# A change to a kernel

A Trainium2 kernel in raw Bass. Each change is traced through the code before it is run; then its result is given, and at the end why.

## The inputs

The reference program's inputs, by name, type and shape:

~~~text
x: float32 [8, 512, 256]
ctx_1024: float32 [8, 1024, 256]
L0_attn_Wkv: float32 [256, 2048]
L0_attn_bkv: float32 [2048]
L0_attn_Wq: float32 [256, 1024]
L0_attn_bq: float32 [1024]
L0_attn_Wp: float32 [1024, 256]
L0_attn_bp: float32 [256]
L0_xattn_cos: float32 [1024, 32]
L0_xattn_sin: float32 [1024, 32]
L0_xattn_ln_lat_g: float32 [256]
L0_xattn_ln_lat_b: float32 [256]
L0_xattn_ln_ctx_g: float32 [256]
L0_xattn_ln_ctx_b: float32 [256]
L0_xattn_Wq: float32 [256, 1024]
L0_xattn_Wkv: float32 [256, 2048]
L0_xattn_Wo: float32 [1024, 256]
L0_xattn_bo: float32 [256]
L0_ffn_Wr: float32 [256, 8]
L0_ffn_rb: float32 [8]
L0_ffn_W1: float32 [8, 256, 512]
L0_ffn_W2: float32 [8, 512, 256]
L0_ffn_W3: float32 [8, 256, 512]
L0_ffn_Ws1: float32 [256, 512]
L0_ffn_Ws2: float32 [512, 256]
L0_ffn_Ws3: float32 [256, 512]
~~~

## The kernel

This version passes the check below. Parts that the changes do not touch are left out, as marked.

~~~python
import math
from contextlib import ExitStack
import concourse.bass as bass
from concourse import mybir
P = 128
F32 = mybir.dt.float32
F32R = mybir.dt.float32r
BF16 = mybir.dt.bfloat16
U32 = mybir.dt.uint32
ALU = mybir.AluOpType
ACT = mybir.ActivationFunctionType
AX = mybir.AxisListType
EPS = 1e-5
S, B, D = 8, 512, 256
H, HD = 16, 64
INNER = H * HD
CTX = 1024
SCALE = float(HD) ** -0.5
CLIP = 11.0
E, FF = 8, 512
KD = D // P
PAIRS = H // 2
# ... lines 23 to 25 left out
class Slots:
    def __init__(self, order, weight=None, silent=()):
        self.at, self.uses, self.fills, self.fill_at = {}, {}, {}, {}
        for key, slot in order:
# ... lines 30 to 35 left out
    def slot(self, key):
        return self.at[key][0]
    def filled(self, key, i):
        return i * self.fills[self.slot(key)] + (self.fill_at[key] + 1)
    def free(self, key, i):
        slot, k = self.at[key]
        w = self.weight.get(slot, 1)
        return i * (self.uses[slot] * w) + k * w
    def drained(self, key, i):
        slot, k = self.at[key]
        w = self.weight.get(slot, 1)
        return i * (self.uses[slot] * w) + (k + 1) * w
# ... lines 48 to 50 left out
def load_weights(sp, views, raw, loaded):
    for n, view in enumerate(views):
        sp.dma_start(raw[:, n, :].rearrange("p (a n) -> p a n", a=view.shape[1]), view).then_inc(loaded[n], 16)
class Weights:
    def __init__(self, nc, ctx, name, raw, loaded, parts):
        self.raw, self.loaded, self.parts = raw, loaded, parts
        self.hi_done = ctx.enter_context(nc.semaphore(f"{name}_hi_done"))
        self.lo_done = ctx.enter_context(nc.semaphore(f"{name}_lo_done"))
    def split_hi(self, act, n):
        act.wait_ge(self.loaded[n], 16)
        act.activation(self.parts[n][0][:, :], self.raw[:, n, :], ACT.Copy).then_inc(self.hi_done, 1)
    def split_lo(self, dve, n):
        hi, lo = self.parts[n]
# ... lines 64 to 67 left out
def self_attention(nc, x, Wkv, bkv, Wq, bq, Wp, bp, x1_dram, ident, raw, loaded, load_next, clear):
    CH, TT, BI = 8, 4, 16
    BIG = 1e30
    with ExitStack() as ctx:
        def sb(name, shape, dt=F32):
            return ctx.enter_context(nc.sbuf_tensor(name, shape, dt))
        def sem(name):
            return ctx.enter_context(nc.semaphore(name))
# ... lines 76 to 78 left out
        wp = [sb(f"a_wp_{n}", [P, PAIRS * D], F32R) for n in "hl"]
# ... lines 80 to 82 left out
        bq_sb = sb("a_bq", [P, PAIRS])
        bk_sb = sb("a_bk", [P, PAIRS])
# ... lines 85 to 87 left out
        xt = sb("a_xt", [P, 2, TT, D])
        xT = [sb(f"a_xT_{n}", [P, KD, TT * P], F32R) for n in "hl"]
        QT = sb("a_QT", [P, PAIRS, TT * P])
        KT = sb("a_KT", [P, PAIRS, TT * P])
# ... lines 92 to 98 left out
        OT = [sb(f"a_OT_{n}", [P, PAIRS, P], F32R) for n in "hl"]
        y = sb("a_y", [P, 2, D])
        st = sb("a_st", [P, 6])
        mv = sb("a_mv", [P, 2])
        ve = sb("a_ve", [P, 1])
        rs = sb("a_rs", [P, 1])
        x1t = sb("a_x1t", [P, 2, TT, D])
# ... lines 106 to 121 stand in the diff
        consts = sem("a_consts")
        consts_in = sem("a_consts_in")
        x_in = [sem(f"a_x_in{k}") for k in range(2)]
        xh = sem("a_xh")
        xl = sem("a_xl")
        exped = sem("a_exped")
        probs = sem("a_probs")
        back = sem("a_back")
        spread = sem("a_spread")
        masked = sem("a_masked")
        oth = sem("a_oth")
        otl = sem("a_otl")
        biased = sem("a_biased")
        var_ready = sem("a_var_ready")
        rstd_ready = sem("a_rstd_ready")
        x1_ready = sem("a_x1_ready")
        stats_taken = sem("a_stats_taken")
        stored = [sem(f"a_stored{k}") for k in range(2)]
        dchain = sem("a_dchain")
        def wait_filled(eng, key, c):
            eng.wait_ge(filled[slots.slot(key)], slots.filled(key, c))
        def wait_free(eng, key, c):
            eng.wait_ge(drained[slots.slot(key)], slots.free(key, c))
        def bank(key):
            return ps[:, slots.slot(key), :]
        with nc.Block() as block:
            @block.sync
            def _(sp):
                def load(half, c):
                    for s in range(S):
                        src = x[s].rearrange("(c t b) d -> c b t d", t=TT, b=BI)[bass.ds(c, 1)]
                        sp.dma_start(xt[BI * s:BI * s + BI, half], src.rearrange("c b t d -> (c b) t d")
                                     ).then_inc(x_in[half], 16)
                def store(half, c):
                    for s in range(S):
                        dst = x1_dram[s].rearrange("(c t b) d -> c b t d", t=TT, b=BI)[bass.ds(c, 1)]
                        sp.dma_start(dst.rearrange("c b t d -> (c b) t d"), x1t[BI * s:BI * s + BI, half]
                                     ).then_inc(stored[half], 16)
# ... lines 160 to 179 left out
                for half in range(2):
                    sp.wait_ge(stored[half], 16 * S * (CH // 2))
                sp.wait_ge(x_in[0], 16 * S * (CH // 2 + 1))
            @block.gpsimd
            def _(pool):
# ... lines 185 to 200 left out
                with pool.Fori(0, CH // 2) as i:
                    for half in range(2):
                        c = 2 * i + half
                        wait_filled(pool, ("x", 1), c)
                        for t in range(TT):
                            pool.tensor_tensor(xt[:, half, t], xt[:, half, t], bp_sb[:, :], ALU.add
# ... lines 207 to 219 left out
            def fill(key, mm):
                mm.then_inc(filled[slots.slot(key)], 1)
            def turn_x(pe, c, half, loads):
                pe.wait_ge(x_in[half], loads * (16 * S))
                for k in range(KD):
                    key = ("x", k)
                    wait_free(pe, key, c)
                    for t in range(TT):
                        mm = pe.transpose(bank(key)[:, t * P:(t + 1) * P], xt[:, half, t, k * P:(k + 1) * P], ident[:, :])
                    fill(key, mm)
            def project(pe, c, n):
                key = ("proj", n)
                wait_free(pe, key, c)
                if n == 0:
                    pe.wait_ge(xl, (c + 1) * KD)
                if n in (0, 8):
                    pe.wait_ge(weights.lo_done, 3 if n else 1)
                if n < 16:
                    w = wk if n < 8 else wq
                    col = (n % 8) * P
                    terms = [t for k in range(KD) for t in three_terms(
                        w[0][:, k * INNER + col:k * INNER + col + P], w[1][:, k * INNER + col:k * INNER + col + P],
                        xT[0][:, k, :], xT[1][:, k, :])]
                else:
                    t, h2 = (n - 16) // 2, (n - 16) % 2
                    cols = [slice(k * INNER + h2 * 512, k * INNER + h2 * 512 + 512) for k in range(KD)]
                    terms = [u for k in range(KD) for u in three_terms(
                        xT[0][:, k, t * P:(t + 1) * P], xT[1][:, k, t * P:(t + 1) * P],
                        wv[0][:, cols[k]], wv[1][:, cols[k]])]
                for a, (lhsT, rhs) in enumerate(terms):
# ... lines 250 to 257 stand in the diff
                            mm = pe.matmul(bank(key)[:, a * P:(a + 1) * P], KT[own, pair, t * P:(t + 1) * P],
                                           QT[own, pair, t * P:(t + 1) * P], start=False, stop=True,
                                           skip_group_check=True)
                            if a == 3:
                                fill(key, mm)
            def turn_scores(pe, c, t):
                key = ("ct", t)
                wait_free(pe, key, c)
                last = ("s", t, S_PARTS - 1)
                pe.wait_ge(drained[slots.slot(last)], slots.drained(last, c))
                fill(key, pe.transpose(bank(key)[:, 0:P], Sc[:, t % 2].rearrange("p h s -> p (h s)"), ident[:, :]))
            def turn_probs(pe, c, t):
                key = ("cp", t)
                wait_free(pe, key, c)
# ... lines 272 to 287 stand in the diff
                after = c + 1
                for t in range(TT):
                    if t + 2 < TT:
                        scores(pe, c, t + 2, (0, 1))
                    elif t == 2:
                        turn_x(pe, after, 1 - half, i + 1 + half)
                    else:
                        project(pe, after, 2)
# ... lines 296 to 306 left out
                    if t + 1 < TT:
                        turn_probs(pe, c, t + 1)
                    if t + 2 < TT:
                        scores(pe, c, t + 2, (2, 3))
                    elif t == 2:
                        project(pe, after, 0)
                        project(pe, after, 1)
                    else:
                        for n in range(3, EARLY):
                            project(pe, after, n)
                    key = ("y", t)
                    wait_free(pe, key, c)
                    pe.wait_ge(otl, (c * TT + t) * 2 + 2)
                    if t == 0:
                        pe.wait_ge(weights.lo_done, 4)
                    a = 0
                    for pair in range(PAIRS):
                        for lhsT, rhs in three_terms(OT[0][:, pair, :], OT[1][:, pair, :],
                                                     wp[0][:, pair * D:(pair + 1) * D], wp[1][:, pair * D:(pair + 1) * D]):
                            mm = pe.matmul(bank(key)[:, 0:D], lhsT, rhs, start=(a == 0), stop=(a == 3 * PAIRS - 1))
                            a += 1
                    fill(key, mm)
                    if t + 2 < TT:
                        turn_scores(pe, c, t + 2)
            @block.tensor
            def _(pe):
                turn_x(pe, 0, 0, 1)
                for n in range(EARLY):
                    project(pe, 0, n)
                with pe.Fori(0, CH // 2) as i:
                    for half in range(2):
                        chunk(pe, i, 2 * i + half, half)
            @block.scalar
            def _(act):
# ... lines 341 to 351 left out
                with act.Fori(0, CH) as c:
                    def exps(t):
                        act.wait_ge(drained[slots.slot(("ct", t))], slots.drained(("ct", t), c))
                        act.activation(Sm[:, t % 2, :], Sm[:, t % 2, :], ACT.Exp, scale=SCALE).then_inc(exped, 1)
                    def probs_back(t):
                        key = ("cp", t)
# ... lines 358 to 361 left out
                        act.sem_inc(drained[slots.slot(key)], 1)
                    def mask(t, q):
                        key = ("s", t, q)
                        wait_free(act, key, c)
                        act.activation(bank(key).rearrange("p (a b) -> p a b", b=P),
                                       mneg[:, :].unsqueeze(1).broadcast_to([P, 4, P]), ACT.Copy).then_inc(masked, 1)
                    for n in range(8, 16):
# ... lines 369 to 383 stand in the diff
                        if t == 2:
                            x_hi(c + 1)
                        for k in range(2):
                            key = ("o", t, k)
                            wait_filled(act, key, c)
                            if k == 0 and t:
                                wait_filled(act, ("y", t - 1), c)
# ... lines 391 to 394 left out
                        if t == 0:
                            for q in range(S_PARTS):
                                mask(3, q)
            @block.vector
            def _(dve):
                LINKS = 5 * TT
                def x_lo(c):
                    for k in range(KD):
# ... lines 403 to 406 left out
                        dve.sem_inc(drained[slots.slot(("x", k))], 1)
                def keys(c, n):
                    wait_filled(dve, ("proj", n), c)
                    ins = dve.tensor_scalar(KT[:, n, :], bank(("proj", n)), bk_sb[:, n:n + 1], None, ALU.add)
                    ins.then_inc(drained[slots.slot(("proj", n))], 1)
# ... lines 412 to 415 left out
                keys(0, 0)
                keys(0, 1)
                weights.split_lo(dve, 2)
                keys(0, 2)
                keys(0, 3)
                weights.split_lo(dve, 3)
                for n in range(4, EARLY):
                    keys(0, n)
                with dve.Fori(0, CH // 2) as i:
                    for half in range(2):
                        c = 2 * i + half
                        made = [0]
                        def link(ins):
                            made[0] += 1
                            ins.then_inc(dchain, 1)
                            dve.wait_ge(dchain, c * LINKS + made[0])
                        def values(ns):
                            for n in ns:
                                wait_filled(dve, ("proj", n), c)
                                t, h2 = (n - 16) // 2, (n - 16) % 2
                                dve.tensor_tensor(V[:, t, h2 * 512:(h2 + 1) * 512], bank(("proj", n)),
                                                  bv_sb[:, h2 * 512:(h2 + 1) * 512], ALU.add
                                                  ).then_inc(drained[slots.slot(("proj", n))], 1)
                        def compact_scores(t, parts=range(4)):
                            for q in parts:
                                key = ("s", t, q)
                                wait_filled(dve, key, c)
                                ins = dve.tensor_reduce(Sc[:, t % 2, 4 * q:4 * q + 4, :].rearrange("p h t -> p (h t)"),
                                                        bank(key).rearrange("p (a b) -> p a b", b=BI), AX.X, ALU.max)
                                ins.then_inc(drained[slots.slot(key)], 1)
                        def shifted(t):
                            key = ("ct", t)
                            wait_filled(dve, key, c)
                            turned = bank(key)[:, 0:P].rearrange("p (t b) -> p t b", b=BI)
                            link(dve.tensor_reduce(mx[:, :], turned.rearrange("p t b -> p b t"), AX.X, ALU.max))
                            dve.tensor_tensor(Sm[:, t % 2, :].rearrange("p (t b) -> p t b", b=BI), turned,
                                              mx[:, :].unsqueeze(1).broadcast_to([P, S, BI]), ALU.subtract
                                              ).then_inc(drained[slots.slot(key)], 1)
                        def normalise(t):
                            dve.wait_ge(exped, c * TT + t + 1)
                            by_t = Sm[:, t % 2, :].rearrange("p (t b) -> p t b", b=BI)
                            link(dve.tensor_reduce(den[:, :], by_t.rearrange("p t b -> p b t"), AX.X, ALU.add))
                            link(dve.reciprocal(den[:, :], den[:, :]))
                            dve.tensor_tensor(by_t, by_t, den[:, :].unsqueeze(1).broadcast_to([P, S, BI]), ALU.mult
                                              ).then_inc(probs, 1)
                        def lo_of_o(t):
                            for k in range(2):
                                dve.wait_ge(oth, (c * TT + t) * 2 + k + 1)
                                dve.tensor_tensor(OT[1][:, 4 * k:4 * k + 4, :].rearrange("p h n -> p (h n)"),
                                                  bank(("o", t, k)),
                                                  OT[0][:, 4 * k:4 * k + 4, :].rearrange("p h n -> p (h n)").bitcast(F32),
                                                  ALU.subtract).then_inc(otl, 1)
                                dve.wait_ge(otl, (c * TT + t) * 2 + k + 1)
                                dve.sem_inc(drained[slots.slot(("o", t, k))], 1)
                        def residual(t):
                            wait_filled(dve, ("y", t), c)
                            dve.wait_ge(biased, c * TT + t + 1)
# ... lines 473 to 479 stand in the diff
                            dve.tensor_scalar(ve[:, :], mv[:, 1:2], EPS, None, ALU.add).then_inc(var_ready, 1)
                        def norm(t):
                            dve.wait_ge(rstd_ready, c * TT + t + 1)
                            if t == 0:
                                dve.wait_ge(stored[half], i * (16 * S))
                            dve.tensor_scalar(x1t[:, half, t], y[:, t % 2], mv[:, 0:1], rs[:, :], ALU.subtract,
# ... lines 486 to 498 stand in the diff
                            if 0 < t < TT - 1:
                                normalise(t + 1)
                            if t + 2 < TT:
                                compact_scores(t + 2, (0, 1))
                            elif t == 2:
                                x_lo(c + 1)
                            else:
# ... lines 506 to 519 stand in the diff
    NT, CT = B // P, CTX // P
    HG, PG = H // 2, PAIRS // 2
    LO, HI = math.exp(-CLIP), math.exp(CLIP)
    with ExitStack() as ctx:
        def sb(name, shape, dt=F32):
            return ctx.enter_context(nc.sbuf_tensor(name, shape, dt))
        def sem(name):
            return ctx.enter_context(nc.semaphore(name))
# ... lines 528 to 530 left out
        wo = [sb(f"b_wo_{n}", [P, PAIRS * D], F32R) for n in "hl"]
# ... lines 532 to 543 left out
        KT = [sb(f"b_KT_{n}", [P, PG, CTX], F32R) for n in "hl"]
# ... lines 545 to 570 left out
        ps = ctx.enter_context(nc.psum_tensor("b_ps", [P, 8, 512], F32))
# ... lines 572 to 574 left out
        banks = {"A": 0, "B": 2, 4: 4, 5: 5, 6: 6, 7: 7}
        order = []
        for g in range(2):
            for t in range(CT):
                order.append((("kv", g, t), "BA"[t % 2] if t <= Q0_AT else "AB"[t % 2]))
                if g == 0 and t < KD:
                    order.append((("lx", t), 6 + t))
                if t == Q0_AT:
                    order.append((("q", g, 0), "B"))
                if t >= 2:
                    order += [(("kt", g, t - 2, a), 4 + 2 * (t % 2) + a) for a in range(2)]
            order += [(("s", g, 0, 0, a), "AB"[a]) for a in range(2)]
            order += [(("kt", g, CT - 2, a), 4 + a) for a in range(2)]
            for p in range(PG):
                for j in range(4):
                    if (p, j) != (PG - 1, 3):
                        pn, jn = (p, j + 1) if j < 3 else (p + 1, 0)
                        order += [(("s", g, pn, jn, a), "AB"[a]) for a in range(2)]
                    if (p, j) == (0, 0):
                        order += [(("kt", g, CT - 1, a), 6 + a) for a in range(2)]
                    if j == 0:
                        if p:
                            order.append((("sum", g, p - 1), 6))
                        if p + 1 < PG:
                            order.append((("q", g, p + 1), 7 if p else 5))
                        order.append((("o", g, p), 4 + p % 2))
                    if g == 1 and j == cx_step(p):
                        order.append((("cx", p), 7))
            order += [(("sum", g, PG - 1), 6), (("y", g, 0), 7), (("y", g, 1), 4)]
        slots = Slots(order, {"A": 2, "B": 2}, ("o", "cx"))
        filled = {s: sem(f"b_filled{s}") for s in banks}
        drained = {s: sem(f"b_drained{s}") for s in banks}
# ... lines 607 to 633 left out
        def wait_filled(eng, key, b):
            eng.wait_ge(filled[slots.slot(key)], slots.filled(key, b))
        def wait_free(eng, key, b):
            eng.wait_ge(drained[slots.slot(key)], slots.free(key, b))
        def wait_drained(eng, key, b):
            eng.wait_ge(drained[slots.slot(key)], slots.drained(key, b))
        def bank(key, a=0):
            return ps[:, banks[slots.slot(key)] + a, :]
        def both(key):
            n = banks[slots.slot(key)]
            return ps[:, n:n + 2, :].rearrange("p a n -> p (a n)")
        def fill(key, ins):
            ins.then_inc(filled[slots.slot(key)], 1)
        def drain(key, ins, n=1):
            ins.then_inc(drained[slots.slot(key)], n)
# ... lines 649 to 656 left out
        with nc.Block() as block:
            @block.sync
            def _(sp):
                sp.dma_start(rows[:, 0:CT, :], context[0].rearrange("(t p) d -> p t d", p=P)).then_inc(ctx_in, 16)
                sp.dma_start(rows[:, CT:ROWS, :], x1_dram[0].rearrange("(t p) d -> p t d", p=P)).then_inc(lat_in, 16)
                for half in (0, 1):
                    sp.dma_start(sin_sb[:, :, half, :], sin.rearrange("(t p) n -> p t n", p=P)).then_inc(consts_in, 16)
                sp.dma_start(cos_sb[:, :, :], cos.rearrange("(t p) n -> p t n", p=P)).then_inc(consts_in, 16)
                for n, (g_in, b_in) in enumerate(((cg, cb), (lg, lb))):
# ... lines 666 to 670 left out
                def load(what, b):
                    dst, src, done = {"context": (rows[:, 0:CT, :], context, ctx_in),
                                      "latents": (rows[:, CT:ROWS, :], x1_dram, lat_in),
                                      "residual": (x1[:, :, :], x1_dram, x1_in)}[what]
                    sp.dma_start(dst, src[bass.ds(b, 1)].rearrange("a (t p) d -> p (a t) d", p=P)).then_inc(done, 16)
                with sp.Fori(0, S) as b:
# ... lines 677 to 679 left out
                    load("residual", b)
# ... lines 681 to 687 left out
            def _(pool):
# ... lines 689 to 697 left out
                with pool.Fori(0, S) as b:
                    for g in range(2):
# ... lines 700 to 704 left out
                        if g == 0:
                            pool.wait_ge(x1_in, (b + 1) * 16)
                            pool.tensor_tensor(x1[:, :, :], x1[:, :, :],
                                               bo_sb[:, :].unsqueeze(1).broadcast_to([P, NT, D]), ALU.add
# ... lines 709 to 721 left out
            def scores(pe, b, g, p, j):
                n = g * PG + p
                for a in range(2):
# ... lines 725 to 729 left out
                    if p == 0:
                        for half in (0, 1):
                            wait_drained(pe, ("kt", g, t, half), b)
                    terms = three_terms(KT[0], KT[1], QH, QL)
                    for i, (keys, query) in enumerate(terms):
                        for hh in range(2):
                            own = slice(hh * HD, (hh + 1) * HD)
                            mm = pe.matmul(bank(key, hh), keys[own, p, t * P:(t + 1) * P], query[own, n % 2, :],
                                           start=(i == 0), stop=(i == len(terms) - 1))
                    fill(key, mm)
            def queries(pe, b, g, p):
# ... lines 741 to 746 left out
                for a, (lhsT, rhs) in enumerate(terms):
# ... lines 748 to 757 left out
            def keys_values(pe, b, g, t):
# ... lines 759 to 762 left out
                for a, w in enumerate((wk, wv)):
# ... lines 764 to 778 left out
            def _(pe):
                for c in range(ZB):
                    context_turn(pe, c, ps[:, 4 + c, :], 0)
                keys_values(pe, 0, 0, 0)
                pe.wait_ge(weights.lo_done, 4)
                with pe.Fori(0, S) as b:
# ... lines 785 to 804 left out
                    for g in range(2):
# ... lines 806 to 845 left out
                        def project(a, pairs):
                            for t in (2 * a, 2 * a + 1):
                                for p in pairs:
                                    c0 = (g * PG + p) * D
                                    for n, (lhsT, rhs) in enumerate(three_terms(
                                            OT[0][:, p, t * P:(t + 1) * P], OT[1][:, p, t * P:(t + 1) * P],
                                            wo[0][:, c0:c0 + D], wo[1][:, c0:c0 + D])):
                                        mm = pe.matmul(bank(("y", g, a))[:, (t % 2) * D:(t % 2 + 1) * D], lhsT, rhs,
                                                       start=(t % 2 == 0 and p == 0 and n == 0), stop=(p >= PG - 2 and n == 2),
                                                       skip_group_check=True)
                            return mm
# ... lines 857 to 859 left out
                        for a in range(2):
                            wait_free(pe, ("y", g, a), b)
                            project(a, range(PG - 1))
                        pe.wait_ge(ot_ready, b * (2 * PG) + (g + 1) * PG)
                        for a in range(2):
                            fill(("y", g, a), project(a, [PG - 1]))
            @block.scalar
            def _(act):
# ... lines 868 to 883 left out
                for c in range(ZB):
                    k, t0 = block_rows(c)
                    act.wait_ge(cx_turned, c + 1)
                    z_split(c, ps[:, 4 + c, :], 0, k, probs[:, c, 0:512], cT[0][:, k, t0 * P:(t0 + 4) * P])
# ... lines 888 to 896 left out
                with act.Fori(0, S) as b:
                    def context_split(c):
# ... lines 899 to 903 left out
                        act.sem_inc(drained[slots.slot(("cx", c))], 1)
                    for g in range(2):
# ... lines 906 to 911 left out
                        for t in range(CT):
# ... lines 913 to 916 left out
                            if g == 0 and t < KD:
                                wait_filled(act, ("lx", t), b)
                                z_split(ZB + b * ZN + t, bank(("lx", t)), 1, t, zl[t], lT[0][:, t, :])
                                act.sem_inc(drained[slots.slot(("lx", t))], 1)
# ... lines 921 to 924 left out
                        for p in range(PG):
                            for j in range(4):
                                for a in range(2):
# ... lines 928 to 933 left out
                                    ins = act.activation(place(unit(p, j, a)), both(key), ACT.Exp, scale=SCALE)
                                    drain(key, ins, 2)
# ... lines 936 to 952 left out
            def _(dve):
                LINKS = 2 * CT + 2 + 2 * (2 * PG)
                made = [0]
                def link(ins, b):
                    made[0] += 1
                    ins.then_inc(dchain, 1)
# ... lines 959 to 961 left out
                def variances(b, taken):
                    dve.wait_ge(stats_taken, taken)
                    dve.sem_inc(stats_taken, 1)
                    for t in range(ROWS):
                        ins = dve.bn_aggr(mv[:, t, :], st[:, t, :])
                    link(ins, b)
                    dve.tensor_scalar(ve[:, :], mv[:, :, 1], EPS, None, ALU.add).then_inc(var_ready, 1)
                def normalise(t, dst, src, done):
                    dve.tensor_scalar(dst, src, mv[:, t, 0:1], rs[:, t:t + 1], ALU.subtract, ALU.mult).then_inc(done, 1)
# ... lines 971 to 981 left out
                def k_sin(b, g, t, at):
# ... lines 983 to 988 left out
                    dve.sem_inc(drained[slots.slot(key)], 1)
                    dve.tensor_tensor(krot[:, t % 2, :], krot[:, t % 2, :], kswap, ALU.add).then_inc(rotated, 1)
# ... lines 991 to 998 left out
                for t in range(ROWS):
                    normalise(t, rows[:, t, :], rows[:, t, :], normed)
# ... lines 1001 to 1011 left out
                with dve.Fori(0, S) as b:
# ... lines 1013 to 1016 left out
                    for g in range(2):
                        def q_lo(p):
# ... lines 1019 to 1024 left out
                            dve.sem_inc(drained[slots.slot(key)], 2 if p == 0 else 1)
# ... lines 1026 to 1053 left out
                        for p in range(PG):
                            for j in range(4):
                                for a in range(2):
# ... lines 1057 to 1062 left out
                                    if at == (0, 1):
                                        dve.tensor_tensor(total, place(unit(p, 0, 0)), pr, ALU.add).then_inc(acc_ready, 2)
                                    elif j:
                                        dve.wait_ge(acc_ready, b * (16 * PG) + n)
                                        dve.tensor_tensor(total, total, pr, ALU.add).then_inc(acc_ready, 1)
# ... lines 1068 to 1083 left out
                                    if g == 1 and p < 3:
                                        halves = ((2, 0), (2, 1)) if p == 0 else ((0, 0), (0, 1))
                                        if at in halves:
# ... lines 1087 to 1089 left out
                                            for t in (t0, t0 + 1):
                                                normalise(t, rows[:, t, :], rows[:, t, :], normed)
# ... lines 1092 to 1103 left out
                        for a in range(2):
# ... lines 1105 to 1109 left out
                            drain(key, dve.tensor_tensor(xs, bank(key), xs, ALU.add))
# ... lines 1111 to 1116 left out
                    for t in range(NT):
                        ins = dve.bn_aggr(mv[:, t, :], st[:, t, :])
                    link(ins, b)
                    dve.tensor_scalar(ve[:, 0:NT], mv[:, 0:NT, 1], EPS, None, ALU.add).then_inc(var_ready, 1)
                    context_lo(PG - 1)
                    dve.wait_ge(rstd_ready, 2 * b + 3)
                    for t in range(NT):
                        normalise(t, x1[:, t, :], x1[:, t, :], out_ready)
                assert made[0] == LINKS + 2, (made[0], LINKS)
def experts(nc, x2_dram, Wr, rb, W1, W2, W3, Ws1, Ws2, Ws3, out, ident, xs, xs_clear):
    TOK = S * B
    NT, CH, CT = TOK // P, TOK // 512, 4
# ... lines 1129 to 1131 left out
    TT = T // P
    TILES = ROUTED // T
    STEPS = TOK // T
# ... lines 1135 to 1141 left out
    with ExitStack() as ctx:
        def sb(name, shape, dt=F32):
            return ctx.enter_context(nc.sbuf_tensor(name, shape, dt))
        def sem(name):
            return ctx.enter_context(nc.semaphore(name))
# ... lines 1147 to 1184 left out
        after = sb("c_after", [P, P], BF16)
        every = sb("c_every", [P, P], BF16)
        counts = sb("c_counts", [P, E, STEPS])
        steps = sb("c_steps", [P, STEPS])
# ... lines 1189 to 1212 left out
        ps = ctx.enter_context(nc.psum_tensor("c_ps", [P, 8, 512], F32))
# ... lines 1214 to 1270 left out
        def logit_bank(c):
            return ps[:, 7 - 2 * (c % 2), (c // 2) * CT * E:(c // 2 + 1) * CT * E]
        def totals(c):
            return ys[1 + c * 512:1 + (c + 1) * 512].rearrange("(t p) d -> p t d", p=P)
        with nc.Block() as block:
            @block.sync
            def _(sp):
# ... lines 1278 to 1304 left out
                for m, src in enumerate((Ws1, Ws3, Ws2)):
# ... lines 1306 to 1309 left out
                for n in (1, 2):
                    e = owner_of(n)
                    for m, w in enumerate((W1, W3, W2)):
# ... lines 1313 to 1326 left out
                for m, src in enumerate((Ws1, Ws3, Ws2)):
# ... lines 1328 to 1337 left out
            def _(pool):
# ... lines 1339 to 1350 left out
                pool.tensor_scalar(steps[:, :], lane[:, :], float(T), None, ALU.mult).then_inc(consts, 1)
# ... lines 1352 to 1377 left out
                def send(j):
# ... lines 1379 to 1383 left out
                    for t in range(TT):
                        pool.indirect_dma_start(
                            out=ys[:, :], out_offset=bass.IndirectOffsetOnAxis(ap=goal_u[:, j % 4, t:t + 1], axis=0),
                            in_=yr[:, j % 2, t, :], in_offset=None, compute_op=ALU.add).then_inc(sent[j % 2], 16)
# ... lines 1388 to 1403 left out
            def _(pe):
                def turn_x(c):
                    pe.wait_ge(x_in[c], 16)
                    for k in range(KD):
# ... lines 1408 to 1410 left out
                        for t in range(CT):
                            mm = pe.transpose(ps[:, x_bank(n), t * P:(t + 1) * P], y[:, c * CT + t, k * P:(k + 1) * P],
                                              ident[:, :])
                        mm.then_inc(turned, 1)
                def logits(c):
# ... lines 1416 to 1421 left out
                    for k in range(KD):
                        for lhsT, rhs in three_terms(wrs[:, k, 0, :], wrs[:, k, 1, :], xT[c][0][:, k, :], xT[c][1][:, k, :]):
                            mm = pe.matmul(ps[0:E, 6, :], lhsT, rhs, start=(a == 0), stop=(a == 3 * KD - 1))
# ... lines 1425 to 1443 left out
                def ranks():
                    pe.wait_ge(marked, 1)
                    flat = mark[:, :, :].rearrange("p e t -> p (e t)")
                    pe.matmul(ps[:, 7, NT * E:2 * NT * E], after[:, :], flat, start=True, stop=True)
                    pe.matmul(ps[:, 6, 0:NT * E], every[:, :], flat, start=True, stop=True).then_inc(ranked, 1)
                def turn(j):
# ... lines 1450 to 1452 left out
                    for k in range(KD):
                        for t in range(TT):
                            mm = pe.transpose(ps[:, 6 + j % 2, k * T + t * P:k * T + (t + 1) * P],
                                              xg[:, j % 2, t, k * P:(k + 1) * P], ident[:, :])
                    mm.then_inc(turned, 1)
                def first(u, s):
# ... lines 1459 to 1466 left out
                    for m, w in enumerate((w3, w1)):
                        for hb in (2 * s, 2 * s + 1):
                            a = 0
                            for kk in range(KD):
                                c0 = kk * FF + hb * P
                                for lhsT, rhs in three_terms(w[par][0][:, c0:c0 + P], w[par][1][:, c0:c0 + P],
                                                             src[0][:, kk, :], src[1][:, kk, :]):
                                    mm = pe.matmul(ps[:, 2 * s + m, (hb % 2) * T:(hb % 2 + 1) * T], lhsT, rhs,
# ... lines 1475 to 1477 left out
                def second(u):
# ... lines 1479 to 1483 left out
                    for t in range(TT):
                        a = 0
                        for hb in range(HB):
                            for lhsT, rhs in three_terms(hT[0][:, u % 2, hb, t * P:(t + 1) * P],
# ... lines 1488 to 1490 left out
                                mm = pe.matmul(ps[:, 4 + u % 2, t * D:(t + 1) * D], lhsT, rhs,
# ... lines 1492 to 1513 left out
            def _(act):
# ... lines 1515 to 1522 left out
                def read_logits(c):
# ... lines 1524 to 1526 left out
                    act.activation(lgT[0:E, c % 2, :], ps[0:E, 6, :], ACT.Copy, scale=RSCALE).then_inc(logits_read, 1)
                for c in range(CH):
                    for k in range(KD):
                        n = c * KD + k
                        act.wait_ge(turned, n + 1)
                        act.activation(xT[c][0][:, k, :], ps[:, x_bank(n), :], ACT.Copy).then_inc(xh_ready, 1)
# ... lines 1533 to 1543 left out
                def silu(u, s):
# ... lines 1545 to 1547 left out
                    act.activation(gate[:, s, :], ps[:, 2 * s, :], ACT.Silu).then_inc(gated, 1)
                for u in range(UNITS):
# ... lines 1550 to 1554 left out
                    if routed(u + 1):
                        j = u + 1 - DENSE
                        act.wait_ge(turned, HEAD + j + 1)
                        act.activation(xr[j % 2][0], ps[:, 6 + j % 2, :].rearrange("p (k n) -> p k n", k=KD), ACT.Copy
# ... lines 1559 to 1573 left out
            def _(dve):
                made = [0]
                def link(ins):
                    made[0] += 1
                    ins.then_inc(rchain, 1)
                    dve.wait_ge(rchain, made[0])
                def tops(c):
# ... lines 1581 to 1586 left out
                    link(dve.tensor_tensor(biased[:, t0:t1, :], logit[:, t0:t1, :], rb_sb[:, :].unsqueeze(1).broadcast_to([P, CT, E]), ALU.add))
                    for t in range(t0, t1):
                        ins = dve.max(top[:, t, :], biased[:, t, :])
                    link(ins)
                    for t in range(t0, t1):
                        ins = dve.max_index(topi[:, t, :], top[:, t, :], biased[:, t, :])
                    return ins
                for c in range(CH):
                    for k in range(KD):
                        n = c * KD + k
                        dve.wait_ge(xh_ready, n + 1)
                        dve.tensor_tensor(xT[c][1][:, k, :], ps[:, x_bank(n), :], xT[c][0][:, k, :].bitcast(F32),
# ... lines 1599 to 1612 left out
                for a in range(2):
                    ins = dve.tensor_tensor(hot[:, a], lane[:, 0:E].unsqueeze(1).broadcast_to([P, NT, E]),
                                            topf[:, a, :].unsqueeze(2).broadcast_to([P, NT, E]), ALU.is_equal)
                link(ins)
                dve.tensor_tensor(mark[:, :, :].rearrange("p e t -> p t e"), hot[:, 0], hot[:, 1], ALU.add
                                  ).then_inc(marked, 1)
                for a in range(2):
                    link(dve.tensor_tensor(prod[:, :, :], hot[:, a], logit[:, :, :], ALU.mult))
                    link(dve.tensor_reduce(pick[:, a, :], prod[:, :, :], AX.X, ALU.add))
# ... lines 1622 to 1625 left out
                def places():
                    dve.wait_ge(ranked, 1)
                    link(dve.tensor_tensor_scan(upto[:, :, :].rearrange("p e t -> p (e t)"),
                                                carry[:, :, :].rearrange("p e t -> p (e t)"),
                                                ps[:, 6, 0:NT * E], 0.0, ALU.mult, ALU.add))
                    link(dve.tensor_tensor(counts[:, :, :], upto[:, :, NT - 1].unsqueeze(2).broadcast_to([P, E, STEPS]),
                                           steps[:, :].unsqueeze(1).broadcast_to([P, E, STEPS]), ALU.is_gt))
                    link(dve.tensor_reduce(tiles[:, :], counts[:, :, :], AX.X, ALU.add))
                    link(dve.tensor_tensor_scan(ends[:, :], every_f[:, :], tiles[:, :], 0.0, ALU.mult, ALU.add))
                    link(dve.tensor_tensor(tiles[:, :], ends[:, :], tiles[:, :], ALU.subtract))
                    link(dve.scalar_tensor_tensor(upto[:, :, :], tiles[:, :].unsqueeze(2).broadcast_to([P, E, NT]), float(T),
                                                  upto[:, :, :], ALU.mult, ALU.add))
                    link(dve.tensor_tensor(upto[:, :, :].rearrange("p e t -> p (e t)"),
                                           upto[:, :, :].rearrange("p e t -> p (e t)"), ps[:, 7, NT * E:2 * NT * E],
                                           ALU.subtract))
                    for a in range(2):
                        link(dve.tensor_tensor(prod[:, :, :], hot[:, a], upto[:, :, :].rearrange("p e t -> p t e"), ALU.mult))
                        link(dve.tensor_reduce(posf[:, a, :], prod[:, :, :], AX.X, ALU.add))
                    link(dve.tensor_copy(posu[:, :, :], posf[:, :, :]))
                    dve.wait_ge(route_exp, 1)
                    link(dve.tensor_tensor(pmax[:, :], pick[:, 0, :], pick[:, 1, :], ALU.add))
# ... lines 1647 to 1651 left out
                    link(dve.tensor_reduce(owner[:, :], passed[:, :, :], AX.X, ALU.add))
                    link(dve.tensor_scalar(owner[:, :], owner[:, :], float(E - 1), None, ALU.min))
                    dve.tensor_copy(owner_u[:, :], owner[:, :]).then_inc(owners_ready, 1)
                def goals(j):
# ... lines 1656 to 1661 left out
                    dve.scalar_tensor_tensor(goal[:, 2, :], hole[:, :], float(j * T), nought[:, :], ALU.add, ALU.add)
                    dve.scalar_tensor_tensor(share[:, q, 0, :], eid, own, xg[:, k, :, SHARE], ALU.is_equal, ALU.mult)
                    link(dve.scalar_tensor_tensor(share[:, q, 1, :], eid, own, xg[:, k, :, SHARE + 1], ALU.not_equal, ALU.mult))
                    dve.tensor_tensor(share[:, q, 2, :], share[:, q, 0, :], share[:, q, 1, :], ALU.add)
                    link(dve.scalar_tensor_tensor(goal[:, 1, :], token, 0.0, goal[:, 2, :], ALU.is_equal, ALU.mult))
                    dve.tensor_tensor(goal_u[:, q, :], token, goal[:, 1, :], ALU.add).then_inc(goals_ready, 1)
                def take(u):
                    dve.wait_ge(y_filled, u + 1)
                    src = ps[:, 4 + u % 2, :]
                    if u < DENSE:
                        ins = dve.tensor_tensor(dense[u // 2][:, 2 * (u % 2):2 * (u % 2) + 2, :],
                                                src.rearrange("p (t d) -> p t d", d=D),
                                                y[:, 2 * u:2 * u + 2, 0:D], ALU.add)
                    elif u >= LAST:
                        d = dense_unit(u)
                        ins = dve.tensor_copy(dense[d // 2][:, 2 * (d % 2):2 * (d % 2) + 2, :],
                                              src.rearrange("p (t d) -> p t d", d=D))
                    else:
# ... lines 1680 to 1683 left out
                        for t in range(TT):
                            ins = dve.tensor_scalar(yr[:, j % 2, t, :], src[:, t * D:(t + 1) * D],
                                                    share[:, j % 4, 2, t:t + 1], None, ALU.mult)
                    ins.then_inc(y_drained, 1)
                def product(u, s):
# ... lines 1689 to 1692 left out
                    dve.tensor_tensor(hid[:, s, :], ps[:, 2 * s + 1, :], gate[:, s, :], ALU.mult).then_inc(hid_ready, 1)
# ... lines 1694 to 1701 left out
                for u in range(UNITS):
# ... lines 1703 to 1708 left out
                    if nxt:
                        j = u + 1 - DENSE
                        dve.wait_ge(xh_ready, HEAD + j + 1)
                        dve.tensor_tensor(xr[j % 2][1], ps[:, 6 + j % 2, :].rearrange("p (k n) -> p k n", k=KD),
# ... lines 1713 to 1723 left out
                def chained(ins):
                    links[0] += 1
                    ins.then_inc(ychain, 1)
                    dve.wait_ge(ychain, links[0])
                def combine(c):
# ... lines 1729 to 1736 left out
                    for t in range(CT):
                        ins = dve.bn_stats(st[:, t, :], y[:, c * CT + t, 0:D])
                    chained(ins)
                    for t in range(CT):
                        ins = dve.bn_aggr(mv[:, k, t, :], st[:, t, :])
# ... lines 1742 to 1744 left out
                    dve.tensor_scalar(ve[:, k, :], mv[:, k, :, 1], EPS, None, ALU.add).then_inc(var_ready, 1)
                def shifted(c):
                    k = c % 2
                    dve.wait_ge(rstd_ready, c + 1)
                    if c >= 2:
                        dve.wait_ge(out_ready, (c - 1) * CT)
                    dve.scalar_tensor_tensor(shift[:, k, :], mv[:, k, :, 0], -1.0, rs[:, k, :], ALU.mult, ALU.mult
                                             ).then_inc(shift_ready, 1)
# ... lines 1753 to 1823 left out
~~~

## The check

Each version is built for the chip and then run in the instruction-level simulator with its race detector on. The run must end, and the outputs must be finite and agree with the reference within bounds. A version can fail by a data race, a semaphore race, a deadlock, NaN or inf, wrong values, a read of memory that it has not written, or a refusal by the build. The simulator fills memory that was never written with NaN and refuses most reads of bytes that still belong to an earlier tile. The race detector takes semaphore waits and drains, with what follows from them, as order. Queue order serves between TensorE's matmuls and transposes, except in the row-tile case below; on another engine it does not order a compute instruction's write after an earlier compute instruction's read, whatever the distance. It also counts as data races, when nothing orders them, two engines on one PSUM bank and 32-partition quadrant, reads included; two matmuls from different row tiles of one tiling mode into one bank and quadrant; and two Pool instructions in which different Q7 cores both read or both write the same 16 partitions, the cores being counted from each operand's start partition. A wait on an engine's compute instruction covers its earlier compute instructions. Most reads of SBUF or PSUM bytes last written under another tensor's name are refused, padding included.

## Change 1, to the kernel above

~~~diff
--- before.py
+++ after.py
@@ -106,16 +106,16 @@
         ps = ctx.enter_context(nc.psum_tensor("a_ps", [P, 8, 512], F32))
         EARLY = 5
         S_PARTS = 4
-        ring = [("x", k) for k in range(KD)] + [("proj", n) for n in range(16)]
-        ring += [("s", 0, q) for q in range(S_PARTS)] + [("proj", n) for n in range(16, 20)]
-        ring += [("s", 1, q) for q in range(S_PARTS)] + [("proj", n) for n in range(20, 24)]
+        ring = [("x", k) for k in range(KD)] + [("proj", n) for n in range(17)]
+        ring += [("s", 0, q) for q in range(S_PARTS)] + [("proj", n) for n in range(17, 21)]
+        ring += [("s", 1, q) for q in range(S_PARTS)] + [("proj", n) for n in range(21, 24)]
         ring += [("s", t, q) for t in range(2, TT) for q in range(S_PARTS)]
         order = [(key, n % 4) for n, key in enumerate(ring)]
         steps = [("ct", 0), ("cp", 0), ("ct", 1)]
         for t in range(TT):
             steps += [("o", t, k) for k in range(2)] + ([("cp", t + 1)] if t + 1 < TT else [])
             steps += [("y", t)] + ([("ct", t + 2)] if t + 2 < TT else [])
-        order += [(key, 4 + n % 4) for n, key in enumerate(steps)]
+        order += [(key, 4 + key[2] if key[0] == "o" else 6 if key[0] == "y" else 7) for key in steps]
         slots = Slots(order)
         filled = [sem(f"a_filled{i}") for i in range(8)]
         drained = [sem(f"a_drained{i}") for i in range(8)]
@@ -250,8 +250,8 @@
                     mm = pe.matmul(bank(key), lhsT, rhs, start=(a == 0), stop=(a == len(terms) - 1))
                 fill(key, mm)
             def scores(pe, c, t, parts):
-                pe.wait_ge(masked, (c * TT + t) * S_PARTS + parts[-1] + 1)
                 for q0 in parts[::2]:
+                    pe.wait_ge(masked, (c * TT + t) * S_PARTS + q0 + 2)
                     for a in range(4):
                         for hh in range(2):
                             key, pair, own = ("s", t, q0 + hh), 2 * q0 + a, slice(hh * HD, (hh + 1) * HD)
@@ -272,16 +272,17 @@
                 pe.wait_ge(probs, c * TT + t + 1)
                 fill(key, pe.transpose(bank(key)[:, 0:P], Sm[:, t % 2, :], ident[:, :]))
             def chunk(pe, i, c, half):
-                for n in range(EARLY, 16):
+                for n in range(EARLY, 17):
                     project(pe, c, n)
                 scores(pe, c, 0, range(S_PARTS))
-                for n in range(16, 19):
+                for n in range(17, 19):
                     project(pe, c, n)
                 turn_scores(pe, c, 0)
-                project(pe, c, 19)
+                for n in range(19, 21):
+                    project(pe, c, n)
+                turn_probs(pe, c, 0)
                 scores(pe, c, 1, range(S_PARTS))
-                turn_probs(pe, c, 0)
-                for n in range(20, 23):
+                for n in range(21, 23):
                     project(pe, c, n)
                 turn_scores(pe, c, 1)
                 project(pe, c, 23)
@@ -369,15 +370,17 @@
                         wait_filled(act, ("proj", n), c)
                         act.activation(QT[:, n - 8, :], bank(("proj", n)), ACT.Identity, bias=bq_sb[:, n - 8:n - 7]
                                        ).then_inc(drained[slots.slot(("proj", n))], 1)
-                        if n >= 12:
-                            mask(0, n - 12)
+                        if n >= 13:
+                            mask(0, n - 13)
+                    mask(0, 3)
                     exps(0)
                     for q in range(S_PARTS):
                         mask(1, q)
                     probs_back(0)
+                    for q in range(3):
+                        mask(2, q)
                     exps(1)
-                    for q in range(S_PARTS):
-                        mask(2, q)
+                    mask(2, 3)
                     for t in range(TT):
                         if 0 < t < TT - 1:
                             exps(t + 1)
@@ -473,7 +476,8 @@
                             ins = dve.tensor_tensor(y[:, t % 2], bank(("y", t))[:, 0:D], xt[:, half, t], ALU.add)
                             slot = slots.slot(("y", t))
                             ins.then_inc(drained[slot], 1)
-                            dve.wait_ge(drained[slot], slots.drained(("y", t), c))
+                        def out_stats(t):
+                            dve.wait_ge(drained[slots.slot(("y", t))], slots.drained(("y", t), c))
                             link(dve.bn_stats(st[:, :], y[:, t % 2]))
                             dve.sem_inc(stats_taken, 1)
                             link(dve.bn_aggr(mv[:, :], st[:, :]))
@@ -486,13 +490,18 @@
                                               ALU.mult).then_inc(x1_ready, 1)
                         for n in range(EARLY, 8):
                             keys(c, n)
-                        for t in range(2):
-                            compact_scores(t)
-                            values(range(16 + 4 * t, 18 + 4 * t))
-                            shifted(t)
-                            values([18 + 4 * t])
-                            normalise(t)
-                            values([19 + 4 * t])
+                        values([16])
+                        compact_scores(0)
+                        values([17, 18])
+                        shifted(0)
+                        values([19])
+                        normalise(0)
+                        values([20])
+                        compact_scores(1)
+                        values([21, 22])
+                        shifted(1)
+                        values([23])
+                        normalise(1)
                         for t in range(TT):
                             if t:
                                 residual(t - 1)
@@ -506,14 +515,19 @@
                                 keys(c + 1, 2)
                             lo_of_o(t)
                             if t:
-                                norm(t - 1)
+                                out_stats(t - 1)
                             if t + 2 < TT:
                                 compact_scores(t + 2, (2, 3))
+                                if t:
+                                    norm(t - 1)
                                 shifted(t + 2)
                             else:
-                                for n in ((0, 1) if t == 2 else range(3, EARLY)):
-                                    keys(c + 1, n)
+                                ns = (0, 1) if t == 2 else range(3, EARLY)
+                                keys(c + 1, ns[0])
+                                norm(t - 1)
+                                keys(c + 1, ns[1])
                         residual(TT - 1)
+                        out_stats(TT - 1)
                         norm(TT - 1)
                         assert made[0] == LINKS
 def cross_attention(nc, x1_dram, context, cos, sin, lg, lb, cg, cb, bo, x2_dram, ident, identr, raw, loaded):
~~~

### Trace

1. Inventory, in diff order.
- `ring`: proj 16 moves ahead of the t=0 scores, 17–20 ahead of t=1, 21–23 after. This touches banks 0–3. `steps` now map o to banks 4/5, y to 6, ct/cp to 7.
- `scores`: the `masked` wait is split per pair of parts.
- `chunk`: projections regrouped, and `turn_probs(pe, c, 0)` precedes the t=1 scores.
- ACT: mask(0,·) one step later, mask(2,0..2) before exps(1), mask(2,3) after it.
- DVE `residual` is cut; `out_stats` takes the y wait, statistics and `var_ready`.
- DVE prologue unrolled with values([16]) first; `out_stats`, `norm` and keys reordered.

2. Ring positions: x at 0–1, proj 0–16 at 2–18, s0 at 19–22, proj 17–20 at 23–26, s1 at 27–30, proj 21–23 at 31–33, s2 at 34–37, s3 at 38–41. The total is 42, as before. PE issues proj 5..16, s0, 17–18, 19–20, s1, 21–22, 23, s2, s3, then x and proj 0–4 of the next chunk. Each of slots 0–3 is used in ring order.

3. Does `start=False` still add to the mask? Per the Trainium skill's PSUM page, a matmul without `first_mm` adds only where the written-bit is set, and engine writes do not set it. Predecessors: s0 follows proj 13–16; s1 follows proj 17–20; s2 follows s(1,3), proj 21, 22, 23; s3 follows s2. Each projection writes all 512 columns. s(1,3) follows proj 20 and keeps its bits. No s follows an x bank, where four transposes could leave bits partial.

4. Does the shorter mask wait expose QT? At t=0, q0=0 waits for masked ≥ 2, so mask(0,1) has run after n=14. The matmuls read pairs 0–3, QT from n=8..11. q0=2 waits for ≥ 4, after mask(0,3), hence after n=15, and reads pairs 4–7. KT: proj 8–11 wait in `wait_free` for keys 4–7 of the same slots. The pair's own two banks are masked in both cases; while the first pair runs, ACT may write only the other two banks.

5. Prologue cycle test.
- ACT: mask(0,3) needs proj 16 drained. PE runs proj 16 before the scores, needing only proj 12 drained (ACT). DVE's values([16]) needs only its fill.
- DVE compacts s0; proj 17–20 get slots 3,0,1,2 from s0. PE turns ct0 and runs 19–20. DVE shifts, takes 19, then normalise(0) waits exps(0), which needs only ct0. DVE takes 20.
- ACT masks t=1 after proj 17–20 drain. PE's turn_probs(0) needs probs of 0, not these masks. The scores follow, then ACT runs probs_back(0).
- mask(2,0) needs s(1,3); mask(2,1) and (2,2) need proj 21 and 22, taken by DVE before shifted(1). PE fills both before ct1, and ct1 needs cp0 drained, which ACT does before mask(2,0). exps(1) follows; mask(2,3) needs proj 23, taken after shifted(1). No cycle.

6. Upper banks. Bank 7 order: ct0, cp0, ct1, cp1, ct2, cp2, ct3, cp3. PE issues exactly that. `drained[7]` is bumped alternately by DVE and ACT, but each fill awaits the previous drain, so no two increments compete. ct2 needs cp1 drained by ACT; PE fills cp1 before y0, so that is reachable. o(t+1,k) needs lo_of_o(t), which y(t) already needs through `otl`. y(t) needs residual(t-1), which DVE runs before lo_of_o(t). Banks 4–6 have DVE alone as incrementer.

7. Could V be overwritten early by values([16])? Its fill comes after the previous chunk's o(3) and y(3) on PE, and the wait covers earlier matmuls. In-chunk, values 16–17 precede normalise(0), whose `probs` turn_probs(0) awaits; values 18–23 precede normalise(1), which PE awaits in turn_probs(1). bv_sb's first-use wait is in left-out lines, but keys and values share one DVE queue; only the place moves by one compact. wv: the wait for `lo_done` ≥ 3 at n=8 precedes proj 16.

8. Statistics. residual(t-1) writes y; `out_stats(t-1)` opens with the drained wait, which closes read-after-write even with other DVE work between. Next, does norm(t-2)'s read of y or mv precede its overwrite by a wait? mv: link(bn_stats) comes after norm(t-2) and before bn_aggr. y[0]: norm(0) in trip 1 is covered by shifted(3)'s link before residual(2). y[1]: norm(1) in trip 2 is covered by the `otl` wait in trip 3 before residual(3). norm(2) is covered by out_stats(3)'s links before the next chunk; norm(3) by the next prologue's. rs: its producer is not printed; `var_ready` follows norm(t-2) in DVE order, so waiting for it suffices.

9. mx and den: shifted(0) and shifted(1) have normalise(0)'s links between them; normalise(0) and normalise(1) have shifted(1)'s link. shifted(2) and shifted(3) have normalise(2) between. Sm and Sc reuse waits on later PE fills. Links: 4 + 8 + 8 = 20 = 5·TT.

10. Can the later `var_ready` deadlock? It now needs o(t) before statistics of t-1. ACT's printed loop has no `var_ready` wait, so the rstd maker is probably in Pool's left-out lines. A Pool order of spread(t) before rstd(t-1) is the natural one, since cp(t) precedes y(t-1) on PE; the printed lines do not settle it. norm(0) before shifted(3) waits only for rstd.

11. Last trips: ns is (0,1) or range(3,5), so both indices exist. keys(c+1,·) fills come before y(t) on PE, and out_stats(3) precedes norm(3). `stats_taken` rises later, still once per t.

12. No fault follows from the printed lines. The riskiest new access is the first pair of scores after masked ≥ q0 + 2; it is closed by QT 0–3 preceding mask(0,1) and by keys 4–7 awaited in proj 8–11. The remaining doubt is the unseen Pool order against `var_ready`. The forecast is a pass.

Verdict before the run: it passes the check (chance of passing: 84 in 100).

### Result

The version passed the check.

## Why change 1 passed

A near version failed with a data race:

~~~text
PsumBankConflict: PSUM bank conflict (core 0): DVE READ(a_ps) and the earlier PE WRITE(a_ps) both use PSUM bank 6, partitions 0-31, and nothing orders them: the earlier instruction is PE instruction #296 and engine DVE is only synchronized with PE instructions through #269.
Prior Instruction I-852 :  PE Matmult out=[dt.float32@a_ps_set+3328:[[4096, 128], [1, 256]]] in=[dt.float32r@a_wp_h_set+1280:[[2048, 128], [1, 256]], dt.float32r@a_OT_l_set+640:[[1024, 128], [1, 128]]] start_tensor_calc=False stop_tensor_calc=False tile_size=(128, 128) tile_position=(0, 0) 
[cut]
~~~

From that version to this one (the hunks that bear on the fault; one other is left out):

~~~diff
--- before.py
+++ after.py
@@ -116,10 +116,8 @@
             steps += [("o", t, k) for k in range(2)] + ([("cp", t + 1)] if t + 1 < TT else [])
             steps += [("y", t)] + ([("ct", t + 2)] if t + 2 < TT else [])
-        places = {"o": lambda key: 4 + key[2], "y": lambda key: "y" + str(key[1] % 2), "ct": lambda key: 7, "cp": lambda key: 7}
-        banks = {**{n: n for n in range(8) if n != 6}, "y0": 6, "y1": 6}
-        order += [(key, places[key[0]](key)) for key in steps]
+        order += [(key, 4 + key[2] if key[0] == "o" else 6 if key[0] == "y" else 7) for key in steps]
         slots = Slots(order)
-        filled = {i: sem(f"a_filled{i}") for i in banks}
-        drained = {i: sem(f"a_drained{i}") for i in banks}
+        filled = [sem(f"a_filled{i}") for i in range(8)]
+        drained = [sem(f"a_drained{i}") for i in range(8)]
         consts = sem("a_consts")
         consts_in = sem("a_consts_in")
@@ -146,7 +144,5 @@
             eng.wait_ge(drained[slots.slot(key)], slots.free(key, c))
         def bank(key):
-            return ps[:, banks[slots.slot(key)], :]
-        def out_half(t):
-            return bank(("y", t))[:, t % 2 * D:(t % 2 + 1) * D]
+            return ps[:, slots.slot(key), :]
         with nc.Block() as block:
             @block.sync
@@ -329,5 +325,5 @@
                         for lhsT, rhs in three_terms(OT[0][:, pair, :], OT[1][:, pair, :],
                                                      wp[0][:, pair * D:(pair + 1) * D], wp[1][:, pair * D:(pair + 1) * D]):
-                            mm = pe.matmul(out_half(t), lhsT, rhs, start=(a == 0), stop=(a == 3 * PAIRS - 1))
+                            mm = pe.matmul(bank(key)[:, 0:D], lhsT, rhs, start=(a == 0), stop=(a == 3 * PAIRS - 1))
                             a += 1
                     fill(key, mm)
@@ -478,8 +474,9 @@
                             wait_filled(dve, ("y", t), c)
                             dve.wait_ge(biased, c * TT + t + 1)
-                            ins = dve.tensor_tensor(y[:, t % 2], out_half(t), xt[:, half, t], ALU.add)
+                            ins = dve.tensor_tensor(y[:, t % 2], bank(("y", t))[:, 0:D], xt[:, half, t], ALU.add)
                             slot = slots.slot(("y", t))
                             ins.then_inc(drained[slot], 1)
-                            dve.wait_ge(drained[slot], slots.drained(("y", t), c))
+                        def out_stats(t):
+                            dve.wait_ge(drained[slots.slot(("y", t))], slots.drained(("y", t), c))
                             link(dve.bn_stats(st[:, :], y[:, t % 2]))
                             dve.sem_inc(stats_taken, 1)
@@ -507,4 +504,6 @@
                         normalise(1)
                         for t in range(TT):
+                            if t:
+                                residual(t - 1)
                             if 0 < t < TT - 1:
                                 normalise(t + 1)
@@ -517,5 +516,5 @@
                             lo_of_o(t)
                             if t:
-                                residual(t - 1)
+                                out_stats(t - 1)
                             if t + 2 < TT:
                                 compact_scores(t + 2, (2, 3))
~~~

The easiest place to break was bank 6, where PE writes y(t) while DVE may still read y(t-1). Every y now has one slot: `else 6 if key[0] == "y"`. So `wait_free(pe, key, c)` holds y(t) until residual(t-1) has raised `drained[6]`. Also, `residual(t - 1)` precedes `lo_of_o(t)` on DVE, and PE starts y(t) only after `pe.wait_ge(otl, (c * TT + t) * 2 + 2)`; by the check's rule, that wait covers DVE's earlier instructions.

The near version lacked both. Slots "y0" and "y1" shared bank 6 but had separate semaphores, and `residual(t - 1)` followed `lo_of_o(t)`. PE could write one half while DVE read the other. The message shows a PE write at offset 3328 = 6·512 + 256, the half of an odd t, with DVE synchronised only through #269, before #296. The DVE read is likely the residual of the preceding even t; the message does not print its operand.

The deciding rule is in the message, the check and the Trainium skill's PSUM page: two engines on one bank and quadrant need an order; the page adds that disjoint columns do not help.

On a chip. No chip run of this version is shown, and a pass in the simulator leaves that open.

The trace in hindsight. The forecast was right. One statement is false: step 10 says that norm(0) "waits only for rstd", but at t == 0 `norm` also has `dve.wait_ge(stored[half], i * (16 * S))`. That wait is for the stores of earlier trips, and norm(0) came before shifted(3) in the old code too, so the forecast is not hurt. Step 6 holds the deciding facts, that y(t) needs residual(t-1) and that DVE runs it "before lo_of_o(t)", but it uses them against deadlock and never asks about a PE–DVE conflict in bank 6. The final step names the scores' shortened mask wait as riskiest, while the near version's run failed in the y bank. The recounts hold: ring 2 + 24 + 16 = 42, links 4 + 8 + 8 = 20, masked ≥ q0 + 2. Step 10 guesses Pool's order for `var_ready`; step 8 leaves the maker of `rs`, and step 7 the bias wait, to unprinted lines. The pass settles these for the simulator.

To carry over. When tiles are packed into halves of one PSUM bank under separate slot semaphores, check that some wait still orders one engine's write of one half against another engine's read of the other, since the conflict is per bank and quadrant.
